# A change to a kernel

A Trainium2 kernel in raw Bass. Each change is traced through the code before it is run; then its result is given, and at the end why.

## The inputs

The reference program's inputs, by name, type and shape:

~~~text
L0_attn_a_x: float32 [4, 1024, 128]
L0_attn_a_W_DQ: float32 [128, 32]
L0_attn_a_W_UQ: float32 [32, 128]
L0_attn_a_W_QR: float32 [32, 64]
L0_attn_a_W_DKV: float32 [128, 32]
L0_attn_a_W_UK: float32 [32, 128]
L0_attn_a_W_UV: float32 [32, 128]
L0_attn_a_W_KR: float32 [128, 4]
L0_attn_a_W_O: float32 [128, 128]
L0_attn_b_Wc_down: float32 [128, 64]
L0_attn_b_Wq_up: float32 [64, 128]
L0_attn_b_Wkv_up: float32 [64, 16]
L0_attn_b_Wc_proj: float32 [128, 128]
L0_ffn_w_gate: int32 [384, 128]
L0_ffn_w_up: int32 [384, 128]
L0_ffn_w_down: int32 [128, 384]
L1_attn_a_Wl: float32 [32, 128]
L1_attn_a_bl: float32 [32]
L1_attn_a_Wb: float32 [32, 128]
L1_attn_a_Wc: float32 [128, 32]
L1_attn_a_Dp: float32 [128]
L1_attn_b_Wq: float32 [128, 128]
L1_attn_b_bq: float32 [128]
L1_attn_b_Wk: float32 [128, 128]
L1_attn_b_bk: float32 [128]
L1_attn_b_Wv: float32 [128, 128]
L1_attn_b_bv: float32 [128]
L1_attn_b_Wa: float32 [1, 128]
L1_attn_b_ba: float32 [1]
L1_attn_b_Wb: float32 [1, 128]
L1_attn_b_bb: float32 [1]
L1_attn_b_Wg: float32 [128, 128]
L1_attn_b_bg: float32 [128]
L1_attn_b_Wo: float32 [128, 128]
L1_attn_b_bo: float32 [128]
L1_ffn_scale: float32 [128]
L1_ffn_gate_w: float32 [16, 128]
L1_ffn_gate_b: float32 [16]
L1_ffn_mlp1_w: float32 [16, 256, 128]
L1_ffn_mlp1_b: float32 [16, 256]
L1_ffn_mlp2_w: float32 [16, 128, 128]
L1_ffn_mlp2_b: float32 [16, 128]
~~~

## The kernel

This version passes the check below. Parts that the changes do not touch are left out, as marked.

~~~python
from contextlib import ExitStack
import numpy as np
import concourse.bass as bass
from concourse import mybir
F32 = mybir.dt.float32
BF16 = mybir.dt.bfloat16
I32 = mybir.dt.int32
ALU = mybir.AluOpType
ACT = mybir.ActivationFunctionType
AX_X = mybir.AxisListType.X
P = 128
B, S, D = 4, 1024, 128
TOK = B * S
NT = TOK // P
TB = S // P
GW = 512
NG = TOK // GW
GT = GW // P
H, DH, DR = 16, 8, 4
HG = H // 4
LAT_A, LAT_B = 32, 64
HID = 384
HC = HID // P
NS = 32
E, TOPK = 16, 4
# ... lines 26 to 33 left out
class Stage:
    def __init__(self, nc, name):
        self.nc, self.name, self.ctx, self.sems = nc, name, ExitStack(), []
# ... lines 37 to 43 left out
    def sb(self, name, shape, dt=F32):
        return self.ctx.enter_context(self.nc.sbuf_tensor(f"{self.name}_{name}", shape, dt))
    def ps(self, name, shape, dt=F32):
        return self.ctx.enter_context(self.nc.psum_tensor(f"{self.name}_{name}", shape, dt))
    def sem(self, name):
        self.sems.append(self.nc.alloc_semaphore(f"{self.name}_{name}"))
        return self.sems[-1]
    def block(self):
        return self.ctx.enter_context(self.nc.Block())
def spread(ap, n):
    return ap.rearrange("p (a o) -> p a o", o=1).to_broadcast([ap.shape[0], ap.shape[1], n])
EACH = [(g, g + 1) for g in range(NG)]
LATE = [(0, NG // 2), (NG // 2, NG - 1), (NG - 1, NG)]
MOST = [(0, NG - 2), (NG - 2, NG)]
class NormTail:
    def __init__(self, st, X, XnT, C, banks, batches=EACH, gain=None, turned=None, across=False):
        self.X, self.XnT, self.C, self.banks, self.batches, self.gain = X, XnT, C, banks, batches, gain
        self.kinds = 1 if gain is None else 2
        self.across = across
# ... lines 63 to 74 left out
        self.s_xn = [st.sem("t_xn0"), st.sem("t_xn1")]
        self.s_turn = st.sem("t_turn")
        self.s_out = st.sem("t_out")
# ... lines 78 to 86 left out
    def tile(self, g, i):
        return i * TB + g if self.across else g * GT + i
    def tiles(self, b):
        return slice(self.batches[b][0] * GT, self.batches[b][1] * GT)
    def batch(self, g):
        return next(b for b, (lo, hi) in enumerate(self.batches) if lo <= g < hi)
# ... lines 93 to 126 left out
    def centre_act(self, act, g, prepared, some=range(GT)):
        act.wait_ge(self.s_shifts, prepared)
        if g >= 2:
            act.wait_ge(self.s_turn, g - 1)
        for i in some:
            t = g * GT + i
            act.activation(self.xn[:, g % 2, i, :], self.X[:, self.tile(g, i), :], ACT.Identity, bias=self.shifts[:, t:t + 1],
                           scale=self.rstd[:, self.kinds - 1, t:t + 1]).then_inc(self.s_xn[g % 2], 1)
    def centre(self, engine, g):
        engine.wait_ge(self.s_rstd, self.batch(g) + 1)
        if g >= 2:
            engine.wait_ge(self.s_turn, g - 1)
        for i in range(GT):
            t = g * GT + i
# ... lines 141 to 146 stand in the diff
        for i in range(GT):
            t = g * GT + i
            x = self.X[:, self.tile(g, i), :]
            act.activation(x, x, ACT.Identity, bias=self.more[:, 1, t:t + 1],
                           scale=self.more[:, 0, t:t + 1]).then_inc(self.s_keep, 1)
    def turn(self, pe, g):
        pe.wait_ge(self.s_xn[g % 2], GT * (g // 2 + 1))
        if g >= self.banks:
            pe.wait_ge(self.s_out, g - self.banks + 1)
# ... lines 156 to 158 left out
    def out(self, act, g):
        act.wait_ge(self.s_turn, g + 1)
        if self.across:
# ... lines 162 to 164 left out
        src = self.turned[:, g % self.banks, :, :]
        if self.gain is None:
            act.copy(dst, src).then_inc(self.s_out, 1)
        else:
# ... lines 169 to 174 stand in the diff
def load_x(nc, x_in, consts, X, XnT, C, GWT, w_gate, w_up, w_down):
    scale = float(np.float32(1.0 / 127.0))
    tables = [n for n in consts if n in C]
    with Stage(nc, "load") as st:
        raw = st.sb("raw", [P, 3, HC, P], I32)
        wide = st.sb("wide", [P, 3, HC, P])
        turned = st.ps("turned", [P, 3, GW])
        tail = NormTail(st, X, XnT, C, 2)
# ... lines 183 to 190 left out
        block = st.block()
        @block.sync
        def _(sp):
            sp.dma_start(C["ident"][:, :], consts["ident"]).then_inc(ident, 16)
            src = x_in.rearrange("b (t p) d -> p (b t) d", p=P)
            for g in range(NG):
                sp.dma_start(X[:, g * GT:(g + 1) * GT, :], src[:, g * GT:(g + 1) * GT, :]).then_inc(s_x[g], 16)
            sp.dma_start(raw[:, 0, :, :], w_gate.rearrange("(c p) d -> p c d", p=P)).then_inc(s_w, 16)
            sp.dma_start(raw[:, 1, :, :], w_up.rearrange("(c p) d -> p c d", p=P)).then_inc(s_w, 16)
            sp.dma_start(raw[:, 2, :, :], w_down.rearrange("p (c h) -> p c h", c=HC)).then_inc(s_w, 16)
            for name in tables:
                if name != "ident":
                    sp.dma_start(C[name][:, :], consts[name]).then_inc(done, 16)
        @block.tensor
        def _(pe):
            pe.wait_ge(ident, 16)
            for g in range(NG):
                tail.turn(pe, g)
            for k in range(3):
                pe.wait_ge(s_wide, k + 1)
                for c in range(HC):
                    mm = pe.transpose(turned[:, k, c * P:(c + 1) * P], wide[:, k, c, :], C["ident"][:, :])
                mm.then_inc(s_turn, 1)
        @block.scalar
        def _(act):
            tail.root(act, 0)
            for g in range(NG):
                if g + 1 < NG:
                    tail.root(act, g + 1)
                tail.out(act, g)
            for k in range(3):
                act.wait_ge(s_turn, k + 1)
                src = turned[:, k, 0:HC * P].rearrange("p (c n) -> p c n", c=HC)
                act.copy(GWT.turned[:, k, :, :], src).then_inc(s_wT, 1)
# ... lines 225 to 242 left out
def gated_mlp(nc, name, X, XnT, C, GWT):
    with Stage(nc, name) as st:
        act_g = st.sb("act_g", [P, 2, GW])
        hidden = st.sb("hidden", [P, 2, HC, GW])
        gate = st.ps("gate", [P, 2, GW])
        up = st.ps("up", [P, 2, GW])
        down = st.ps("down", [P, 2, GT, P])
        tail = NormTail(st, X, XnT, C, 2, LATE)
# ... lines 251 to 258 left out
        block = st.block()
# ... lines 260 to 304 left out
        def _(pool):
            for g in range(NG // 2):
                tail.centre(pool, g)
        @block.vector
        def _(dve):
            def add(g):
# ... lines 311 to 343 left out
    return sum(w for _, _, w in SEGMENTS[k])
class Scratch:
    def __init__(self, nc, name, shared=False):
        def dram(n, shape, dt=BF16):
            return nc.dram_tensor(f"{name}_{n}", shape, dt, kind="Internal").ap()
        if shared:
            self.qc = dram("qc", (PARTS, ITS, 4 * DH, S))
            self.kc = dram("kc", (PARTS, ITS, DH, S))
            self.mx = dram("mx", (PARTS, ITS, 4, S))
class RotaryScratch:
    def __init__(self, nc, name):
        def dram(n, shape):
            return nc.dram_tensor(f"{name}_{n}", shape, F32, kind="Internal").ap()
        self.q, self.k = dram("q", (B, H, ROWS_A, S)), dram("k", (B, H, DH, S))
        self.kr = dram("kr", (B, HG, DR, S))
# ... lines 359 to 399 left out
        block = st.block()
# ... lines 401 to 516 left out
DIAG, MIXED = (0, 3), 2
QUADS = [[(k, k * P, P) for k in range(4)],
# ... lines 519 to 535 left out
        s_exp = st.sem("exp")
# ... lines 537 to 543 left out
        block = st.block()
# ... lines 545 to 547 left out
        def _(sp):
            for u in range(2):
                sp.sem_inc(s_load[u], 16 * nload)
            with sp.Fori(1, LAST + 1) as r:
                for u in range(2):
                    it = r * 2 + u
                    sp.wait_ge(s_scores, it * (2 * NQ) - 2 * NQ)
                    load(sp, Q, K, it, u, s_load[u])
        @block.gpsimd
        def _(pool):
            pool.memset(Vs[:, :, :, :, :], 0.0).then_inc(s_set, 1)
            pool.wait_ge(s_set, 1)
            pool.memset(Vs[:, :, :, :, DH:DH + 1], 1.0).then_inc(s_set, 1)
            pool.wait_ge(s_set, 2)
            with pool.Fori(0, ITS // 2) as r:
                for u in range(2):
                    it = r * 2 + u
                    pool.wait_ge(s_high, it + 1)
                    src = V[:, bass.ds(it, 1), :, :].squeeze(1).rearrange("p k (j d) -> p k j d", j=4)
                    pool.tensor_copy(Vs[:, u, :, :, 0:DH], src).then_inc(s_vs, 1)
# ... lines 568 to 679 left out
        wo = st.sb("wo", [P, D])
# ... lines 681 to 686 left out
        tail = NormTail(st, X, XnT, C, 2)
# ... lines 688 to 695 left out
        block = st.block()
        @block.sync
        def _(sp):
            sp.dma_start(wo[:, :], w_o).then_inc(s_w, 16)
# ... lines 700 to 798 left out
def attention_a(nc, name, X, XnT, C, W):
    scratch = RotaryScratch(nc, name)
    with ExitStack() as ctx:
        V = ctx.enter_context(nc.sbuf_tensor(f"{name}_V", [P, ITS, TB, 4 * DH], F32))
        Q = ctx.enter_context(nc.sbuf_tensor(f"{name}_Q", [P, 2, S], F32))
        K = ctx.enter_context(nc.sbuf_tensor(f"{name}_K", [P, 2, S], F32))
# ... lines 805 to 821 left out
def project_b(nc, name, XnT, C, W, scratch, V):
    with Stage(nc, name) as st:
# ... lines 824 to 832 left out
        p_w = st.ps("p_w", [P, 2, GW])
# ... lines 834 to 844 left out
        s_out = [st.sem("out0"), st.sem("out1")]
# ... lines 846 to 848 left out
        block = st.block()
# ... lines 850 to 868 left out
        def _(pool):
            for g in range(NG):
                u = g % 2
                for w in range(2):
                    n = rows[w]
                    pool.wait_ge(s_p2, g * 2 + w + 1)
                    pool.tensor_tensor(parts[0:n, u, w, 2, :], rest[0:n, u, w, :], parts[0:n, u, w, 1, :],
                                       ALU.subtract).then_inc(s_p3, 1)
# ... lines 877 to 916 left out
        def _(dve):
            for g in range(NG):
# ... lines 919 to 928 left out
                src = p_v[:, u, :, 0:DH].rearrange("p (o i) e -> p o i e", o=1).to_broadcast([P, HG, GT, DH])
# ... lines 930 to 935 left out
BLOCKS = [[(k, k * P, P) for k in range(4)],
# ... lines 937 to 947 left out
def attend_shared(nc, name, V, OT, C, scale, load, nload, mx):
    with Stage(nc, name) as st:
        Q = st.sb("Q", [QC + PARTS, 2, 4, S], BF16)
        K = st.sb("K", [QC + PARTS, 2, 1, S], BF16)
# ... lines 952 to 957 left out
        M = st.sb("M", [P, 4 * TB])
# ... lines 959 to 971 left out
        s_exp = st.sem("exp")
# ... lines 973 to 985 left out
        block = st.block()
# ... lines 987 to 1017 left out
        def _(pool):
# ... lines 1019 to 1024 left out
            with pool.Fori(0, ITS // 2) as r:
                for u in range(2):
                    it = r * 2 + u
                    pool.wait_ge(s_sum, it * NB + SU0 - NB)
                    src = V[:, bass.ds(it, 1), :, :].squeeze(1)
                    pool.tensor_copy(Vs[:, u, :, 0:DH], src).then_inc(s_vs, 1)
        @block.tensor
        def _(pe):
            def four(table):
                return table[:, :].rearrange("p (a n) -> p a n", a=1).to_broadcast([P, 4, P])
            def make_scores(it, u, i, h):
                pe.wait_ge(s_exp, it * (2 * NB) + (2 * i + h + 1))
                if i in NEAR:
                    for m in (2 * h, 2 * h + 1):
                        kb, q0, w = BLOCKS[i][m]
# ... lines 1040 to 1073 left out
            def sum_values(it, u, p, some_rows):
# ... lines 1075 to 1080 left out
                for n, (i, m) in enumerate(SUM_ORDER[p]):
                    if n and n == len(SUM_ORDER[p]) // 2:
                        some_rows(1)
                    kb, q0, w = BLOCKS[i][m]
# ... lines 1085 to 1171 left out
        def _(dve):
# ... lines 1173 to 1191 left out
            def split(it):
                dve.wait_ge(s_turned, it + 1)
                dve.tensor_scalar(neg[:, :], rows[0:4 * TB, NR - 1, 0:P], -1.0, None, ALU.mult).then_inc(s_split, 1)
                src = neg
                for i in range(PARTS):
                    dve.wait_ge(s_split, it * NSTEP + (2 * i + 1))
                    dve.tensor_copy(parts[:, i, :], src[:, :]).then_inc(s_split, 1)
                    if i < PARTS - 1:
                        dve.wait_ge(s_split, it * NSTEP + (2 * i + 2))
                        dve.tensor_tensor(rest[:, :], src[:, :], parts[:, i, :], ALU.subtract).then_inc(s_split, 1)
                        src = rest
# ... lines 1203 to 1217 left out
def attention_b(nc, name, X, XnT, C, W):
    scratch = Scratch(nc, name, shared=True)
    with ExitStack() as ctx:
        V = ctx.enter_context(nc.sbuf_tensor(f"{name}_V", [P, ITS, TB, DH], F32))
# ... lines 1222 to 1234 left out
FAR = -3.0e38
class Experts:
    def __init__(self, nc, ctx):
        def sb(n, shape, dt=F32):
            return ctx.enter_context(nc.sbuf_tensor(f"experts_{n}", shape, dt))
        self.w1T = sb("w1T", [P, E, P])
        self.w2T = sb("w2T", [P, E, P])
        self.b1 = sb("b1", [P, E])
# ... lines 1243 to 1249 stand in the diff
        wc = st.sb("wc", [P, B, NS])
        wide = st.sb("wide", [P, B, P])
# ... lines 1252 to 1259 left out
        p_w = st.ps("p_w", [P, GW])
        z = st.ps("z", [P, 2, GW])
# ... lines 1262 to 1267 stand in the diff
        s_raw = [st.sem("raw0"), st.sem("raw1")]
        s_zero = st.sem("zero")
# ... lines 1270 to 1273 left out
        s_bu = st.sem("bu")
        s_lam = st.sem("lam")
        s_scan = st.sem("scan")
        s_small = st.sem("small")
        s_few = st.sem("few")
# ... lines 1279 to 1283 left out
        block = st.block()
        @block.sync
        def _(sp):
            sp.dma_start(wl[:, 0, :], W['Wl']).then_inc(s_w, 16)
            sp.dma_start(wl[:, 1, :], W['Wb']).then_inc(s_w, 16)
            sp.dma_start(raw[:, 0, :, :], M['mlp1_w'].rearrange("e (i s) h -> s i e h", s=2)[0]).then_inc(s_raw[0], 16)
            sp.dma_start(raw[:, 1, :, :], M['mlp2_w'].rearrange("e i h -> i e h")).then_inc(s_raw[1], 16)
            tail.load_gain(sp)
            sp.dma_start(b1raw[:, :], M['mlp1_b']).then_inc(s_e, 16)
            sp.dma_start(gw[:, :], M['gate_w']).then_inc(s_e, 16)
            sp.dma_start(EX.b2[:, :], M['mlp2_b']).then_inc(s_e, 16)
            sp.dma_start(EX.gb[:, :], M['gate_b'].rearrange("(o e) -> o e", o=1).to_broadcast([P, E])).then_inc(s_e, 16)
        @block.gpsimd
# ... lines 1297 to 1302 stand in the diff
                if n == 0:
                    pe.wait_ge(s_lam, 1)
# ... lines 1305 to 1330 left out
            for c in range(TB):
# ... lines 1332 to 1337 left out
                for b in range(B):
                    t0 = b * S + c * P
                    mm = pe.matmul(y[:, c % 2, b, :], XnT[:, t0:t0 + P], diag[:, :], start=False, stop=True,
# ... lines 1341 to 1355 stand in the diff
            act.dma_start(bl[:, :], W['bl'].rearrange("(o n q) -> o n q", o=1, q=1).to_broadcast([B, NS, 1])).then_inc(s_bl, 16)
            act.dma_start(dp[:, :], W['Dp'].rearrange("(p o) -> p o", o=1)).then_inc(s_bl, 16)
            def keep_expert(n):
                act.wait_ge(s_eturn, n + 1)
                e = (n % (N // 2)) * GT
                dst = (EX.w1T, EX.w2T)[n // (N // 2)]
# ... lines 1362 to 1365 left out
            act.activation(lam[:, :], z[:, :, :].rearrange("p h n -> p (h n)"), ACT.Sigmoid,
                           bias=bl[:, 0:1]).then_inc(s_lam, 1)
# ... lines 1368 to 1379 stand in the diff
            dve.tensor_copy(wlT[:, :, :], p_w[:, 0:2 * NS].rearrange("p (k n) -> p k n", k=2)).then_inc(s_wT, 1)
            dve.wait_ge(s_zero, 1)
            for b in range(B):
                rows = slice(b * NS, (b + 1) * NS)
                dve.tensor_copy(wide[rows, b, :], p_w[rows, P:2 * P]).then_inc(s_wide, 1)
            dve.wait_ge(s_bl, 32)
            dve.tensor_scalar(diag[:, :], C["ident"][:, :], dp[:, 0:1], None, ALU.mult).then_inc(s_wide, 1)
            dve.wait_ge(s_bu, 1)
            dve.wait_ge(s_lam, 1)
            dve.tensor_tensor_scan(states[:, :], lam[:, :], bu[:, :], 0.0, ALU.mult, ALU.add).then_inc(s_scan, 1)
            for g in range(NG):
                dve.wait_ge(s_y, g + 1)
                xt = X[:, :, :].rearrange("p (b c) d -> p b c d", b=B)[:, :, g, :]
                dve.tensor_tensor(xt, y[:, g % 2, :, :], xt, ALU.add).then_inc(s_res, 1)
                dve.wait_ge(s_res, g + 1)
                tail.stats(dve, g)
# ... lines 1396 to 1487 stand in the diff
        turned = st.ps("turned", [P, 1, GT, P])
        tail = NormTail(st, X, XnT, C, 1, MOST, turned=turned) if result is None else None
        stored = st.sem("stored") if result is not None else None
# ... lines 1491 to 1495 left out
        s_sum = st.sem("sum")
        s_turn = st.sem("turn")
# ... lines 1498 to 1506 stand in the diff
        ROOT_AT = (NG - 2) * E + 9
        OWN = 2
        block = st.block()
        if result is not None:
            @block.sync
            def _(sp):
                dst = result.rearrange("b (t p) d -> p (b t) d", p=P)
                for g in range(NG):
                    tiles = slice(g * GT, (g + 1) * GT)
                    sp.wait_ge(s_sum, E * (g + 1))
                    sp.dma_start(dst[:, tiles, :], X[:, tiles, :]).then_inc(stored, 16)
                sp.wait_ge(stored, 16 * NG)
        @block.tensor
        def _(pe):
            def up(n):
# ... lines 1522 to 1524 left out
                pe.matmul(h[:, n % 2, :], EX.w1T[:, e, :], XnT[:, g * GW:(g + 1) * GW], start=True,
                          stop=True).then_inc(s_h, 1)
            def down(n):
# ... lines 1528 to 1531 left out
                for i in range(GT):
                    mm = pe.matmul(y[:, n % RING, i, :], glu[:, n % RING, i * P:(i + 1) * P], EX.w2T[:, e, :],
# ... lines 1534 to 1539 stand in the diff
                    mm = pe.transpose(turned[0:E, 0, i, :], routes[:, g * GT + i, :], C["ident"][:, :])
                mm.then_inc(s_turn, 1)
            def bias(g):
                pe.wait_ge(s_slot, g + 1)
                if g:
                    pe.wait_ge(s_start, g)
                for i in range(GT):
                    mm = pe.matmul(y_bias[:, i, :], r_slot[:, g % 2, i * P:(i + 1) * P], EX.b2[:, :], start=True,
                                   stop=True)
# ... lines 1549 to 1561 stand in the diff
                    bias(g + 1)
# ... lines 1563 to 1569 left out
        def _(act):
            def copy_slot(g):
                act.wait_ge(s_turn, g + 1)
                if g >= 2:
# ... lines 1574 to 1586 stand in the diff
                    tail.root(act, 0)
                if n in CENTRE_AT:
                    tail.centre_act(act, CENTRE_AT[n], 1, range(GT // 2))
                if n - 1 in CENTRE_AT:
                    tail.centre_act(act, CENTRE_AT[n - 1], 1, range(GT // 2, GT))
# ... lines 1592 to 1599 left out
        def _(dve):
            def limit(n):
# ... lines 1602 to 1604 left out
                dve.tensor_scalar(limited[:, n % RING, :], h[:, n % 2, :], EX.b1[:, n % E:n % E + 1], LIMIT,
                                  ALU.add, ALU.min).then_inc(s_lim, 1)
            def weigh(n):
                g, e = divmod(n, E)
                dve.wait_ge(s_y, n + 1)
                if n >= RING:
# ... lines 1611 to 1628 stand in the diff
                    dve.wait_ge(s_sum, E * g)
# ... lines 1630 to 1635 left out
            for n in range(N - OWN, N):
# ... lines 1637 to 1639 left out
                dve.tensor_tensor(xt, xt, part[:, n % RING, :, :], ALU.add).then_inc(s_sum, 1)
# ... lines 1641 to 1648 left out
        def _(pool):
            for n in range(N - OWN):
                g, e = divmod(n, E)
                pool.wait_ge(s_part, n + 1)
                if e == 0:
                    pool.wait_ge(s_start, g + 1)
                if n:
                    pool.wait_ge(s_sum, n)
                xt = X[:, g * GT:(g + 1) * GT, :]
                pool.tensor_tensor(xt, xt, part[:, n % RING, :, :], ALU.add).then_inc(s_sum, 1)
NCH = S // P
LEVELS = 7
PROJ = 3 * P + 2
# ... lines 1662 to 1668 left out
def delta_project(nc, name, X, XnT, C, W, Kt, Vt, Gt, qT, wo, cols):
    with Stage(nc, name) as st:
# ... lines 1671 to 1673 left out
        bias = st.sb("bias", [P, PROJ])
# ... lines 1675 to 1683 left out
        p_w = st.ps("p_w", [P, 2, GT, P])
        GH = GT // 2
# ... lines 1686 to 1695 left out
        s_gate = st.sem("gate")
# ... lines 1697 to 1699 left out
        s_inv = st.sem("inv")
        s_K = st.sem("K")
        s_V = st.sem("V")
        s_X = st.sem("X")
# ... lines 1704 to 1709 left out
        block = st.block()
        def across(w):
            return w.rearrange("(o n) -> o n", o=1).to_broadcast([P, w.shape[0]])
        @block.sync
        def _(sp):
            for i, n in enumerate(names):
                sp.dma_start(raw[:, i, :], W[n]).then_inc(s_w, 16)
            sp.dma_start(bias[:, 0:P], across(W['bk'])).then_inc(s_b, 16)
            sp.dma_start(bias[:, P:2 * P], across(W['bv'])).then_inc(s_b, 16)
            sp.dma_start(bias[:, 2 * P:3 * P], across(W['bg'])).then_inc(s_b, 16)
# ... lines 1720 to 1777 left out
        def _(pool):
# ... lines 1779 to 1786 left out
                pool.tensor_tensor(Kt[:, tiles, :], found[:, tiles, 0:P], spread(cols["inv"][:, tiles], P),
                                   ALU.mult).then_inc(s_K, 1)
            pool.wait_ge(s_b, 16 * 9)
            for g in range(NG):
                xt = X[:, g * GT:(g + 1) * GT, :]
                more = bo[:, :].rearrange("p (o n) -> p o n", o=1).to_broadcast([P, GT, P])
# ... lines 1793 to 1799 left out
        def _(dve):
# ... lines 1801 to 1805 left out
            more = bias[:, :].rearrange("p (o n) -> p o n", o=1).to_broadcast([P, GH, PROJ])
            def take(g, h):
                dve.wait_ge(s_all, 2 * g + h + 1)
                dve.tensor_tensor(found[:, g * GT + GH * h:g * GT + GH * (h + 1), :],
                                  p_all[:, GH * h:GH * (h + 1), 0:PROJ], more, ALU.add).then_inc(s_found, 1)
# ... lines 1811 to 1831 left out
            dve.tensor_scalar(tmp[:, 2, :], tmp[:, 1, :], 1.0, None, ALU.add).then_inc(s_fin, 1)
            last = slice((NG - 1) * GT, NT)
            dve.wait_ge(s_inv, 2)
            dve.tensor_tensor(Kt[:, last, :], found[:, last, 0:P], spread(cols["inv"][:, last], P), ALU.mult).then_inc(s_K, 1)
            dve.wait_ge(s_act, 2)
            dve.scalar_tensor_tensor(out=cols["la"][:, :], in0=z, scalar=0.0, in1=tmp[:, 3, :], op0=ALU.min,
                                     op1=ALU.subtract).then_inc(s_fin, 1)
def delta_invert(nc, name, C, Kt, cols, TT, WT, LT):
    LANES = 4
# ... lines 1841 to 1848 stand in the diff
        s_lad = [st.sem(f"lad{v}") for v in range(LANES)]
        s_bgk = [st.sem(f"bgk{v}") for v in range(LANES)]
# ... lines 1851 to 1858 left out
        block = st.block()
# ... lines 1860 to 1963 left out
                    dve.tensor_tensor(lad[v][:, :, :], mask("after"), each(cols["la"], r, v), ALU.mult).then_inc(s_lad[v], 1)
# ... lines 1965 to 1981 left out
def delta_scan(nc, name, C, Kt, Vt, Gt, qT, cols, TT, WT, LT):
    with Stage(nc, name) as st:
# ... lines 1984 to 1997 left out
        s_ps = st.sem("ps")
# ... lines 1999 to 2003 left out
        s_st = st.sem("st")
# ... lines 2005 to 2008 left out
        block = st.block()
# ... lines 2010 to 2016 left out
        def _(pool):
            def gate(c):
# ... lines 2019 to 2023 left out
                pool.tensor_tensor(kd[:, c % 2, :, :], at(Kt, c), each(cols["after"], c), ALU.mult).then_inc(s_kd, 1)
# ... lines 2025 to 2082 left out
        def _(act):
            for c in range(NCH):
                act.wait_ge(s_pu, c + 1)
                if c:
                    act.wait_ge(s_put, c)
                act.copy(U[:, :, :], p_u[:, :, :]).then_inc(s_u, 1)
                act.wait_ge(s_put, c + 1)
                if c:
                    act.wait_ge(s_pp, c)
                act.copy(UT[:, :, :], p_ut[:, :, :]).then_inc(s_ut, 1)
        @block.vector
        def _(dve):
# ... lines 2095 to 2107 left out
            for c in range(NCH):
# ... lines 2109 to 2111 left out
                dve.tensor_tensor(o1[:, c % 2, :, :], p_o1[:, :, :], each(cols["upto"], c), ALU.mult).then_inc(s_o1, 1)
# ... lines 2113 to 2116 left out
                dve.tensor_tensor(ST[:, :, :], p_st[:, :, :], STd[:, :, :], ALU.add).then_inc(s_st, 1)
                dve.wait_ge(s_ps, c + 1)
                dve.wait_ge(s_sd, c + 1)
                dve.tensor_tensor(Ss[:, :, :], p_s[:, :, :], Sd[:, :, :], ALU.add).then_inc(s_s, 1)
                if c:
# ... lines 2122 to 2133 stand in the diff
        s_res = st.sem("res")
        block = st.block()
        @block.sync
        def _(sp):
# ... lines 2138 to 2146 stand in the diff
                    for i in range(GT):
                        mm = pe.transpose(turned[:, g % 2, i, :], Gt[:, g * GT + i, :], C["ident"][:, :])
                    mm.then_inc(s_turn, 1)
                if 1 <= g <= NG:
# ... lines 2151 to 2154 left out
                    for i in range(GT):
                        mm = pe.matmul(y[:, h % 2, i, :], gT[:, h % 2, i, :], wo[:, :], start=True, stop=True)
                    mm.then_inc(s_y, 1)
        @block.scalar
        def _(act):
            for g in range(NG):
                act.wait_ge(s_turn, g + 1)
                if g >= 2:
                    act.wait_ge(s_y, g - 1)
# ... lines 2164 to 2182 stand in the diff
                dve.wait_ge(s_y, g + 1)
                xt = X[:, g * GT:(g + 1) * GT, :]
                dve.tensor_tensor(xt, y[:, g % 2, :, :], xt, ALU.add).then_inc(s_res, 1)
                dve.wait_ge(s_res, g + 1)
                tail.stats(dve, g)
# ... lines 2188 to 2199 stand in the diff
        cols = {n: sb(n, [P, NT]) for n in ("la", "beta", "inv", "upto", "after", "whole")}
        wo = sb("wo", [P, P])
        Kt, Vt, Gt = (sb(n, [P, NT, P]) for n in ("K", "V", "G"))
        qT = sb("qT", [P, TOK])
        delta_project(nc, f"{name}p", X, XnT, C, W, Kt, Vt, Gt, qT, wo, cols)
        WT, LT = (sb(n, [P, NT, P]) for n in ("WT", "LT"))
# ... lines 2206 to 2212 stand in the diff
          'L0_ffn_w_gate', 'L0_ffn_w_up', 'L0_ffn_w_down',
          'L1_attn_a_Wl', 'L1_attn_a_bl', 'L1_attn_a_Wb', 'L1_attn_a_Wc', 'L1_attn_a_Dp',
# ... lines 2215 to 2217 left out
          'L1_ffn_scale', 'L1_ffn_gate_w', 'L1_ffn_gate_b', 'L1_ffn_mlp1_w', 'L1_ffn_mlp1_b',
# ... lines 2219 to 2241 left out
STAGES = "afbfsmdm"
def build(nc, I, consts, out):
    with ExitStack() as ctx:
        X = ctx.enter_context(nc.sbuf_tensor("X", [P, NT, D], F32))
        C = {n: ctx.enter_context(nc.sbuf_tensor(f"c_{n}", list(a.shape), F32)) for n, a in consts.items()
             if n not in ("turn_c", "turn_s")}
        XnT = ctx.enter_context(nc.sbuf_tensor("XnT", [P, TOK], F32))
# ... lines 2249 to 2253 left out
        EX = None
        for n, s in enumerate(STAGES):
            if s == "a":
                W = {n: I[f'L0_attn_a_{n}'] for n in ('W_DQ', 'W_UQ', 'W_QR', 'W_DKV', 'W_UK', 'W_UV', 'W_KR', 'W_O')}
                W["turn_c"], W["turn_s"] = consts["turn_c"], consts["turn_s"]
                attention_a(nc, f"attn{n}", X, XnT, C, W)
            if s == "b":
                W = {n: I[f'L0_attn_b_{n}'] for n in ('Wc_down', 'Wq_up', 'Wkv_up', 'Wc_proj')}
                attention_b(nc, f"attn{n}", X, XnT, C, W)
            if s == "s":
# ... lines 2264 to 2278 stand in the diff
                    gate_ctx.close()
def kernel(**inputs):
# ... lines 2281 to 2295 left out
~~~

## The check

Each version is built for the chip and then run in the instruction-level simulator with its race detector on. The run must end, and the outputs must be finite and agree with the reference within bounds. A version can fail by a data race, a semaphore race, a deadlock, NaN or inf, wrong values, a read of memory that it has not written, or a refusal by the build. The simulator fills memory that was never written with NaN and refuses most reads of bytes that still belong to an earlier tile.

## Change 1, to the kernel above

~~~diff
--- before.py
+++ after.py
@@ -141,6 +141,14 @@
             engine.tensor_scalar(self.xn[:, g % 2, i, :], self.X[:, self.tile(g, i), :], self.mv[:, t, 0:1],
                                  self.rstd[:, self.kinds - 1, t:t + 1], ALU.subtract,
                                  ALU.mult).then_inc(self.s_xn[g % 2], 1)
+    def keep_pool(self, pool, g):
+        pool.wait_ge(self.s_more, 2 * (self.batch(g) + 1))
+        pool.wait_ge(self.s_xn[g % 2], GT * (g // 2 + 1))
+        for i in range(GT):
+            t = g * GT + i
+            x = self.X[:, self.tile(g, i), :]
+            pool.tensor_scalar(x, x, self.more[:, 0, t:t + 1], self.more[:, 1, t:t + 1], ALU.mult,
+                               ALU.add).then_inc(self.s_keep, 1)
     def keep(self, act, g):
         act.wait_ge(self.s_more, 2 * (self.batch(g) + 1))
         act.wait_ge(self.s_xn[g % 2], GT * (g // 2 + 1))
@@ -169,6 +177,55 @@
             if g == 0:
                 act.wait_ge(self.s_gcol, 1)
             act.mul(dst, src, self.gcol[:, 1:2]).then_inc(self.s_out, 1)
+class Gates:
+    def __init__(self, nc, ctx):
+        def sb(n, shape):
+            return ctx.enter_context(nc.sbuf_tensor(f"gates_{n}", shape, F32))
+        self.gates = sb("gates", [P, NT, E + 8])
+        self.best = sb("best", [P, NT, 8])
+        self.weight = sb("weight", [P, NT, E])
+    def begin(self, st, tail, XnT, EX, logits):
+        self.tail, self.XnT, self.EX, self.logits = tail, XnT, EX, logits
+        self.diff = st.sb("g_diff", [P, NT, E])
+        self.s_far = st.sem("g_far")
+        self.s_log = st.sem("g_log")
+        self.s_gate = st.sem("g_gate")
+        self.s_best = st.sem("g_best")
+        self.s_diff = st.sem("g_diff")
+        self.s_exp = st.sem("g_exp")
+        self.s_four = st.sem("g_four")
+    def group(self, t, g):
+        if self.tail.across:
+            return t.rearrange("p (b c) e -> p b c e", b=B)[:, :, g, :]
+        return t[:, g * GT:(g + 1) * GT, :]
+    def pad(self, pool):
+        pool.memset(self.gates[:, :, E:E + 8], FAR).then_inc(self.s_far, 1)
+    def score(self, pe, g):
+        pe.wait_ge(self.tail.s_out, g + 1)
+        for i in range(GT):
+            t = self.tail.tile(g, i)
+            mm = pe.matmul(self.logits[:, t * E:(t + 1) * E], self.XnT[:, t * P:(t + 1) * P], self.EX.gwT[:, :],
+                           start=True, stop=True)
+        mm.then_inc(self.s_log, 1)
+    def take(self, dve, g):
+        dve.wait_ge(self.s_log, g + 1)
+        gb = self.EX.gb[:, :].rearrange("p (o e) -> p o e", o=1).to_broadcast([P, GT, E])
+        src = self.group(self.logits.rearrange("p (t e) -> p t e", e=E), g)
+        dve.tensor_tensor(self.group(self.gates[:, :, 0:E], g), src, gb, ALU.add).then_inc(self.s_gate, 1)
+    def sort(self, dve, g):
+        dve.wait_ge(self.s_gate, g + 1)
+        for i in range(GT):
+            t = self.tail.tile(g, i)
+            dve.max(self.best[:, t, :], self.gates[:, t, 0:E]).then_inc(self.s_best, 1)
+    def compare(self, dve):
+        dve.wait_ge(self.s_best, NT)
+        dve.tensor_tensor(self.diff[:, :, :], self.gates[:, :, 0:E], self.best[:, :, 0:1].to_broadcast([P, NT, E]),
+                          ALU.subtract).then_inc(self.s_diff, 1)
+        dve.wait_ge(self.s_diff, 1)
+        dve.memset(self.best[:, :, TOPK:8], FAR).then_inc(self.s_four, 1)
+    def raise_all(self, act):
+        act.wait_ge(self.s_diff, 1)
+        act.activation(self.weight[:, :, :], self.diff[:, :, :], ACT.Exp).then_inc(self.s_exp, 1)
 class GateWeights:
     def __init__(self, nc, ctx):
         self.turned = ctx.enter_context(nc.sbuf_tensor("gate_weights", [P, 3, HC, P], F32))
@@ -1243,7 +1300,7 @@
         self.b2 = sb("b2", [E, P])
         self.gwT = sb("gwT", [P, E])
         self.gb = sb("gb", [P, E])
-def recurrence(nc, name, X, XnT, C, W, gain, M, EX):
+def recurrence(nc, name, X, XnT, C, W, gain, M, EX, gates):
     with Stage(nc, name) as st:
         wl = st.sb("wl", [NS, 2, P])
         wlT = st.sb("wlT", [P, 2, NS])
@@ -1262,6 +1319,7 @@
         bu = st.ps("bu", [P, S])
         y = st.ps("y", [P, 2, B, P])
         tail = NormTail(st, X, XnT, C, 1, gain=gain, across=True)
+        gates.begin(st, tail, XnT, EX, bu[:, 0:GW])
         s_w = st.sem("w")
         s_bl = st.sem("bl")
         s_e = st.sem("e")
@@ -1297,6 +1355,9 @@
         def _(pool):
             pool.memset(wide[:, :, :], 0.0).then_inc(s_zero, 1)
             tail.set_gain(pool)
+            gates.pad(pool)
+            for g in range(NG - 1):
+                tail.keep_pool(pool, g)
         @block.tensor
         def _(pe):
             def turn_expert(n):
@@ -1341,15 +1402,22 @@
                                    skip_group_check=True)
                 mm.then_inc(s_y, 1)
                 turn_expert(c)
-                if c == TB - 1:
+                if c == 1:
                     pe.wait_ge(s_e, 64)
                     pe.transpose(p_w[:, 0:E], b1raw[:, :].rearrange("e (i s) -> e s i", s=2)[:, 0, :],
                                  C["ident"][0:E, 0:E])
                     pe.transpose(p_w[:, E:2 * E], gw[:, :], C["ident"][0:E, 0:E]).then_inc(s_small, 1)
                 if c >= 2:
                     tail.turn(pe, c - 2)
+                if c >= 4:
+                    if c == 4:
+                        pe.wait_ge(s_few, 2)
+                    gates.score(pe, c - 4)
             for g in range(NG - 2, NG):
                 tail.turn(pe, g)
+                gates.score(pe, g - 2)
+            for g in range(NG - 2, NG):
+                gates.score(pe, g)
         @block.scalar
         def _(act):
             act.dma_start(wc[:, :, :], W['Wc'].rearrange("d (o n) -> d o n", o=1).to_broadcast([P, B, NS])).then_inc(s_w, 16)
@@ -1368,12 +1436,15 @@
             for g in range(NG):
                 keep_expert(g)
                 tail.root(act, g)
+                if g >= 1:
+                    tail.centre_act(act, g - 1, g)
                 if g >= 2:
                     tail.out(act, g - 2)
-                    tail.keep(act, g - 2)
-            for g in range(NG - 2, NG):
-                tail.out(act, g)
-                tail.keep(act, g)
+            tail.out(act, NG - 2)
+            tail.centre_act(act, NG - 1, NG)
+            tail.out(act, NG - 1)
+            tail.keep(act, NG - 1)
+            gates.raise_all(act)
         @block.vector
         def _(dve):
             dve.wait_ge(s_turn, 1)
@@ -1396,92 +1467,33 @@
                 tail.shift(dve, g)
                 if g:
                     tail.invert(dve, g - 1)
-                    tail.centre(dve, g - 1)
                     tail.prepare(dve, g - 1)
+                if g == 2:
+                    dve.wait_ge(s_small, 1)
+                    dve.tensor_copy(EX.b1[:, :], p_w[:, 0:E]).then_inc(s_few, 1)
+                    dve.tensor_copy(EX.gwT[:, :], p_w[:, E:2 * E]).then_inc(s_few, 1)
+                if g >= 5:
+                    gates.take(dve, g - 5)
+                if g >= 6:
+                    gates.sort(dve, g - 6)
             tail.invert(dve, NG - 1)
-            tail.centre(dve, NG - 1)
             tail.prepare(dve, NG - 1)
-            dve.wait_ge(s_small, 1)
-            dve.tensor_copy(EX.b1[:, :], p_w[:, 0:E]).then_inc(s_few, 1)
-            dve.tensor_copy(EX.gwT[:, :], p_w[:, E:2 * E]).then_inc(s_few, 1)
-def route(nc, name, XnT, C, EX, routes):
-    with Stage(nc, name) as st:
-        gates = st.sb("gates", [P, NT, E + 8])
-        rest_g = st.sb("rest_g", [P, NT, E + 8])
-        best = st.sb("best", [P, NT, 8])
-        taken = st.sb("taken", [P, NT, E])
-        diff = st.sb("diff", [P, NT, E])
-        weight = st.sb("weight", [P, NT, E])
-        kept = st.sb("kept", [P, NT, E])
-        total = st.sb("total", [P, NT])
-        inv = st.sb("inv", [P, NT])
-        logits = st.ps("logits", [P, B, GW])
-        s_far = st.sem("far")
-        s_log = st.sem("log")
-        s_gate = st.sem("gate")
-        s_best = st.sem("best")
-        s_four = st.sem("four")
-        s_left = st.sem("left")
-        s_diff = st.sem("diff")
-        s_exp = st.sem("exp")
-        s_step = st.sem("step")
-        block = st.block()
-        @block.gpsimd
-        def _(pool):
-            pool.memset(gates[:, :, E:E + 8], FAR).then_inc(s_far, 1)
-        @block.tensor
-        def _(pe):
-            for b in range(B):
-                for i in range(TB):
-                    t = b * TB + i
-                    mm = pe.matmul(logits[:, b, i * E:(i + 1) * E], XnT[:, t * P:(t + 1) * P], EX.gwT[:, :],
-                                   start=True, stop=True)
-                mm.then_inc(s_log, 1)
-        @block.scalar
-        def _(act):
-            act.wait_ge(s_diff, 1)
-            act.activation(weight[:, :, :], diff[:, :, :], ACT.Exp).then_inc(s_exp, 1)
-        @block.vector
-        def _(dve):
-            gb = EX.gb[:, :].rearrange("p (o e) -> p o e", o=1).to_broadcast([P, TB, E])
-            for b in range(B):
-                t = slice(b * TB, (b + 1) * TB)
-                dve.wait_ge(s_log, b + 1)
-                src = logits[:, b, 0:TB * E].rearrange("p (t e) -> p t e", e=E)
-                dve.tensor_tensor(gates[:, t, 0:E], src, gb, ALU.add).then_inc(s_gate, 1)
-                if b:
-                    dve.wait_ge(s_gate, b)
-                    for i in range((b - 1) * TB, b * TB):
-                        dve.max(best[:, i, :], gates[:, i, 0:E]).then_inc(s_best, 1)
-            dve.wait_ge(s_gate, B)
-            for i in range((B - 1) * TB, NT):
-                dve.max(best[:, i, :], gates[:, i, 0:E]).then_inc(s_best, 1)
-            dve.wait_ge(s_best, NT)
-            dve.tensor_tensor(diff[:, :, :], gates[:, :, 0:E], best[:, :, 0:1].to_broadcast([P, NT, E]),
-                              ALU.subtract).then_inc(s_diff, 1)
-            dve.memset(best[:, :, TOPK:8], FAR).then_inc(s_four, 1)
-            dve.wait_ge(s_four, 1)
-            dve.wait_ge(s_far, 1)
-            for t in range(NT):
-                dve.match_replace(rest_g[:, t, :], best[:, t, :], gates[:, t, :], FAR).then_inc(s_left, 1)
-            dve.wait_ge(s_left, NT)
-            dve.tensor_scalar(taken[:, :, :], rest_g[:, :, 0:E], FAR, None, ALU.is_equal).then_inc(s_step, 1)
-            dve.wait_ge(s_step, 1)
-            dve.wait_ge(s_exp, 1)
-            dve.tensor_tensor(kept[:, :, :], weight[:, :, :], taken[:, :, :], ALU.mult).then_inc(s_step, 1)
-            dve.wait_ge(s_step, 2)
-            dve.reduce_sum(total[:, :], kept[:, :, :], AX_X).then_inc(s_step, 1)
-            dve.wait_ge(s_step, 3)
-            dve.reciprocal(inv[:, :], total[:, :]).then_inc(s_step, 1)
-            dve.wait_ge(s_step, 4)
-            dve.tensor_tensor(routes[:, :, :], kept[:, :, :], spread(inv[:, :], E), ALU.mult).then_inc(s_step, 1)
-def experts(nc, name, X, XnT, C, EX, routes, result=None):
+            for g in range(NG - 5, NG):
+                gates.take(dve, g)
+                gates.sort(dve, g - 1)
+            gates.sort(dve, NG - 1)
+            gates.compare(dve)
+def experts(nc, name, X, XnT, C, EX, gates, routes, result=None):
     with Stage(nc, name) as st:
         RING = 4
         limited = st.sb("limited", [P, RING, GW])
         glu = st.sb("glu", [P, RING, GW])
         part = st.sb("part", [P, RING, GT, P])
         r_slot = st.sb("r_slot", [E, 2, GW])
+        others = st.sb("others", [P, 2, GT, E + 8])
+        taken = st.sb("taken", [P, 2, GT, E])
+        total = st.sb("total", [P, 2, GT])
+        inv = st.sb("inv", [P, 2, GT])
         h = st.ps("h", [P, 2, GW])
         y = st.ps("y", [P, RING, GT, P])
         y_bias = st.ps("y_bias", [P, GT, P])
@@ -1498,9 +1510,12 @@
         s_slot = st.sem("slot")
         s_bias = st.sem("bias")
         s_start = st.sem("start")
+        s_left = st.sem("left")
+        s_pick = st.sem("pick")
+        s_route = st.sem("route")
         N = NG * E
-        TURN_AT, BIAS_AT, START_AT = 2, 5, 8
-        STATS_AT = 5
+        TURN_AT, BIAS_AT, START_AT = 4, 7, 10
+        STATS_AT, PICK_AT = 5, 11
         FIRST = (NG - 2) * E + 12
         CENTRE_AT = {FIRST + (2, 3)[c > 2] * c - (0, 2)[c > 2]: c for c in range(NG - 2)} if tail else {}
         TAIL_AT = {n + 2: c for n, c in CENTRE_AT.items()}
@@ -1534,6 +1549,7 @@
                                    start=True, stop=True)
                 mm.then_inc(s_y, 1)
             def turn_routes(g):
+                pe.wait_ge(s_route, g + 1)
                 if g:
                     pe.wait_ge(s_slot, g)
                 for i in range(GT):
@@ -1549,13 +1565,15 @@
                 mm.then_inc(s_bias, 1)
             up(0)
             up(1)
-            turn_routes(0)
-            bias(0)
             for n in range(N):
                 g, e = divmod(n, E)
                 if n + 2 < N:
                     up(n + 2)
                 down(n)
+                if n == 1:
+                    turn_routes(0)
+                if n == 2:
+                    bias(0)
                 if e == TURN_AT and g + 1 < NG:
                     turn_routes(g + 1)
                 if e == BIAS_AT and g + 1 < NG:
@@ -1574,13 +1592,14 @@
                     act.wait_ge(s_bias, g - 1)
                 src = turned[0:E, 0, :, :].rearrange("p i n -> p (i n)")
                 act.copy(r_slot[:, g % 2, :], src).then_inc(s_slot, 1)
-            copy_slot(0)
             for n in range(N):
                 g, e = divmod(n, E)
                 act.wait_ge(s_lim, n + 1)
                 if n >= RING:
                     act.wait_ge(s_y, n - RING + 1)
                 act.activation(glu[:, n % RING, :], limited[:, n % RING, :], ACT.Gelu_apprx_sigmoid).then_inc(s_glu, 1)
+                if n == 2:
+                    copy_slot(0)
                 if e == TURN_AT + 1 and g + 1 < NG:
                     copy_slot(g + 1)
                 if tail and n == ROOT_AT:
@@ -1611,18 +1630,40 @@
                     dve.wait_ge(s_sum, n - RING + 1)
                 r = routes[:, g * GT:(g + 1) * GT, e:e + 1].to_broadcast([P, GT, P])
                 dve.tensor_tensor(part[:, n % RING, :, :], y[:, n % RING, :, :], r, ALU.mult).then_inc(s_part, 1)
+            def pick(g):
+                t, u = slice(g * GT, (g + 1) * GT), g % 2
+                for i in range(GT):
+                    dve.match_replace(others[:, u, i, :], gates.best[:, g * GT + i, :], gates.gates[:, g * GT + i, :],
+                                      FAR).then_inc(s_left, 1)
+                dve.wait_ge(s_left, GT * (g + 1))
+                dve.scalar_tensor_tensor(taken[:, u, :, :], others[:, u, :, 0:E], FAR, gates.weight[:, t, :], ALU.is_equal,
+                                         ALU.mult).then_inc(s_pick, 1)
+                dve.wait_ge(s_pick, 3 * g + 1)
+                dve.reduce_sum(total[:, u, :], taken[:, u, :, :], AX_X).then_inc(s_pick, 1)
+                dve.wait_ge(s_pick, 3 * g + 2)
+                dve.reciprocal(inv[:, u, :], total[:, u, :]).then_inc(s_pick, 1)
+                dve.wait_ge(s_pick, 3 * g + 3)
+                dve.tensor_tensor(routes[:, t, :], taken[:, u, :, :], spread(inv[:, u, :], E), ALU.mult).then_inc(s_route, 1)
             def start(g):
                 dve.wait_ge(s_bias, g + 1)
                 xt = X[:, g * GT:(g + 1) * GT, :]
                 dve.tensor_tensor(xt, y_bias[:, :, :], xt, ALU.add).then_inc(s_start, 1)
             limit(0)
             limit(1)
-            start(0)
+            pick(0)
             for n in range(N):
                 g, e = divmod(n, E)
                 if n + 2 < N:
                     limit(n + 2)
+                if e == 0:
+                    dve.wait_ge(s_route, g + 1)
                 weigh(n)
+                if n == 2:
+                    start(0)
+                if n == 3:
+                    pick(1)
+                if e == PICK_AT and g + 2 < NG:
+                    pick(g + 2)
                 if e == START_AT and g + 1 < NG:
                     start(g + 1)
                 if tail and e == STATS_AT and g:
@@ -1841,8 +1882,8 @@
     with Stage(nc, name) as st:
         def lanes(n):
             return [st.sb(f"{n}{v}", [P, B, P]) for v in range(LANES)]
-        kb, kT, kbT, lad, gt, step = map(lanes, ("kb", "kT", "kbT", "lad", "gt", "step"))
-        bgk = kT
+        kb, kT, kbT, lad, gt = map(lanes, ("kb", "kT", "kbT", "lad", "gt"))
+        bgk, step = kT, kbT
         A = [st.ps(f"bankA{v}", [P, B, P]) for v in range(LANES)]
         Bk = [st.ps(f"bankB{v}", [P, B, P]) for v in range(LANES)]
         s_kb = [st.sem(f"kb{v}") for v in range(LANES)]
@@ -2122,12 +2163,14 @@
                     gather(c - 1)
             weigh(NCH - 1)
             gather(NCH - 1)
-def delta_out(nc, name, X, XnT, Gt, C, wo, gain):
+def delta_out(nc, name, X, XnT, Gt, C, wo, gain, EX, gates):
     with Stage(nc, name) as st:
         gT = st.sb("gT", [P, 2, GT, P])
         turned = st.ps("turned", [P, 2, GT, P])
         y = st.ps("y", [P, 2, GT, P])
+        logits = st.ps("logits", [P, GW])
         tail = NormTail(st, X, XnT, C, 2, gain=gain)
+        gates.begin(st, tail, XnT, EX, logits[:, :])
         s_turn = st.sem("turn")
         s_gT = st.sem("gT")
         s_y = st.sem("y")
@@ -2138,9 +2181,11 @@
             tail.load_gain(sp)
         @block.tensor
         def _(pe):
-            for g in range(NG + 4):
-                if g >= 4:
+            for g in range(NG + 5):
+                if 4 <= g < NG + 4:
                     tail.turn(pe, g - 4)
+                if g >= 5:
+                    gates.score(pe, g - 5)
                 if g < NG:
                     if g >= 2:
                         pe.wait_ge(s_gT, g - 1)
@@ -2164,19 +2209,25 @@
                 act.copy(gT[:, g % 2, :, :], turned[:, g % 2, :, :]).then_inc(s_gT, 1)
                 if g >= 2:
                     tail.root(act, g - 2)
+                if g >= 3:
+                    tail.centre_act(act, g - 3, g - 2)
                 if g >= 4:
                     tail.out(act, g - 4)
-                    tail.keep(act, g - 4)
             for g in range(NG - 2, NG):
                 tail.root(act, g)
+                tail.centre_act(act, g - 1, g)
                 tail.out(act, g - 2)
-                tail.keep(act, g - 2)
+            tail.centre_act(act, NG - 1, NG)
             for g in range(NG - 2, NG):
                 tail.out(act, g)
-                tail.keep(act, g)
+            tail.keep(act, NG - 1)
+            gates.raise_all(act)
         @block.gpsimd
         def _(pool):
             tail.set_gain(pool)
+            gates.pad(pool)
+            for g in range(NG - 1):
+                tail.keep_pool(pool, g)
         @block.vector
         def _(dve):
             for g in range(NG):
@@ -2188,12 +2239,19 @@
                 tail.shift(dve, g)
                 if g:
                     tail.invert(dve, g - 1)
-                    tail.centre(dve, g - 1)
                     tail.prepare(dve, g - 1)
+                if g >= 4:
+                    gates.take(dve, g - 4)
+                if g >= 5:
+                    gates.sort(dve, g - 5)
             tail.invert(dve, NG - 1)
-            tail.centre(dve, NG - 1)
             tail.prepare(dve, NG - 1)
-def delta_rule(nc, name, X, XnT, C, W, gain):
+            for g in range(NG - 4, NG):
+                gates.take(dve, g)
+                gates.sort(dve, g - 1)
+            gates.sort(dve, NG - 1)
+            gates.compare(dve)
+def delta_rule(nc, name, X, XnT, C, W, gain, EX, gates):
     with ExitStack() as ctx:
         def sb(n, shape):
             return ctx.enter_context(nc.sbuf_tensor(f"{name}_{n}", shape, F32))
@@ -2206,7 +2264,7 @@
         TT = XnT
         delta_invert(nc, f"{name}i", C, Kt, cols, TT, WT, LT)
         delta_scan(nc, f"{name}r", C, Kt, Vt, Gt, qT, cols, TT, WT, LT)
-        delta_out(nc, f"{name}o", X, XnT, Gt, C, wo, gain)
+        delta_out(nc, f"{name}o", X, XnT, Gt, C, wo, gain, EX, gates)
 INPUTS = ['L0_attn_a_x', 'L0_attn_a_W_DQ', 'L0_attn_a_W_UQ', 'L0_attn_a_W_QR', 'L0_attn_a_W_DKV',
           'L0_attn_a_W_UK', 'L0_attn_a_W_UV', 'L0_attn_a_W_KR', 'L0_attn_a_W_O',
           'L0_attn_b_Wc_down', 'L0_attn_b_Wq_up', 'L0_attn_b_Wkv_up', 'L0_attn_b_Wc_proj',
@@ -2264,15 +2322,15 @@
                 W = {n: I[f'L1_attn_a_{n}'] for n in ('Wl', 'bl', 'Wb', 'Wc', 'Dp')}
                 M = {n: I[f'L1_ffn_{n}'] for n in ('gate_w', 'gate_b', 'mlp1_w', 'mlp1_b', 'mlp2_w', 'mlp2_b')}
                 EX = Experts(nc, ctx)
-                recurrence(nc, f"scan{n}", X, XnT, C, W, I['L1_ffn_scale'], M, EX)
+                gates = Gates(nc, ctx)
+                recurrence(nc, f"scan{n}", X, XnT, C, W, I['L1_ffn_scale'], M, EX, gates)
             if s == "m":
                 with nc.sbuf_tensor(f"routes{n}", [P, NT, E], F32) as routes:
-                    route(nc, f"route{n}", XnT, C, EX, routes)
-                    experts(nc, f"moe{n}", X, XnT, C, EX, routes, out if n + 1 == len(STAGES) else None)
+                    experts(nc, f"moe{n}", X, XnT, C, EX, gates, routes, out if n + 1 == len(STAGES) else None)
             if s == "d":
                 W = {n: I[f'L1_attn_b_{n}'] for n in ('Wq', 'bq', 'Wk', 'bk', 'Wv', 'bv', 'Wa', 'ba', 'Wb', 'bb',
                                                       'Wg', 'bg', 'Wo', 'bo')}
-                delta_rule(nc, f"delta{n}", X, XnT, C, W, I['L1_ffn_scale'])
+                delta_rule(nc, f"delta{n}", X, XnT, C, W, I['L1_ffn_scale'], EX, gates)
             if s == "f":
                 gated_mlp(nc, f"mlp{n}", X, XnT, C, GWT)
                 if "f" not in STAGES[n + 1:]:
~~~

### Trace

1. Hunks in order.
- NormTail gains `keep_pool`: X in place, `more`, `s_more`, `s_xn`, `s_keep`.
- New class `Gates`: SBUF gates, best, weight, diff; seven semaphores; a `logits` PSUM view.
- `recurrence`: logits are `bu[:, 0:GW]`, pool pads and keeps, PE transposes the small tables at c == 1 and scores, ScalarE centres, VectorE takes and sorts.
- `route` is removed; `experts` gets others, taken, total, inv, `pick`, `s_left`, `s_pick`, `s_route`, and new positions 4, 7, 10, 11.
- `delta_invert`: `step` becomes an alias of `kbT`.
- `delta_out`: a one-bank logits tensor and the same gate work. `build` passes `gates` along.

2. `keep_pool` writes X while `centre_act` reads X. Can the write come early? It waits `s_xn[g % 2]` at `GT * (g // 2 + 1)`. For g=0 that is 4, for g=6 it is 16 on semaphore 0, so all four ScalarE reads of that group have completed. `s_more` at 2(g+1) covers the scalars. Pool keeps groups 0..6 and ScalarE keeps group 7, on disjoint tiles. Both increment `s_keep`; no printed line waits on it. The operands are SBUF only, legal for GpSimd.

3. `centre_act(act, g - 1, g)` waits `s_shifts` at g. Its increments sit in left-out lines; the experts' tail already uses the method after preparation. Whether the gain branch also fills `shifts` cannot be read here.

4. Does the recurrence order deadlock? PE at c does y(c), turn(c-2), score(c-4). turn(2) at c=4 needs centre_act(2), in ScalarE trip 3, which needs VectorE prepare(2) in trip 3 and y(3): issued earlier. score(0) at c=4 needs `s_out` 1, made in ScalarE trip 2. VectorE take(0) at g=5 needs score(0) from c=4. End: out(6), centre 7, out(7) against turn(6), score(4), turn(7), score(5), score(6), score(7): turn(7) needs `s_out` 7, from out(6), which precedes centre 7. No cycle. The wait for `s_few` 2 at c=4 is met by VectorE at g=2, whose `s_small` comes from c=1.

5. Does score overwrite live `bu`? The scan reads all 1024 columns. score(0) waits `s_out` 1, which follows out(0), turn(0), centring, preparation and VectorE's statistics of group 0, issued after `wait_ge(s_res, 1)`. The residual needs y, and y needs the scan's states; the printed chain is long but its start lies in left-out lines. On VectorE itself the scan precedes all of this. The scan's reads have ended.

6. PSUM bank sharing in the logits. `bu[:, 0:GW]` is 512 fp32, 2 KiB, one bank. `score` writes columns t*16 to t*16+16 of it; `take` reads strided columns of the same bank on all 128 partitions. `take(g)` waits `s_log` at g+1, which orders it after score(g). Does anything hold score(g+1) until take(g) ends? `score` waits only `tail.s_out` at g+2. Example in recurrence: VectorE trip 5 issues take(0) after shift(5), invert(4), prepare(4). PE at c=5 does y(5), turn(3), score(1). turn(3) needs centre_act(3), which needs prepare(3) from VectorE trip 4; score(1) needs out(1), ScalarE trip 3. Neither depends on anything in VectorE trip 5 or later. y(6), which could wait on a residual, comes after score(1). So score(1) and take(0) are unordered.

7. Does a later wait close it? Next, take(1) at trip 6 against score(2) at c=6: score(2) needs turn(4), hence prepare(4) in trip 5, issued before take(0) of the same trip. So score(2) is not even ordered after take(0) through that preparation. At the end, takes 3..7 run beside score(5), score(6), score(7). `s_gate`, the semaphore that take itself increments, is waited on by VectorE's sort alone. The pair therefore stays open: a TensorE write and a VectorE read on one bank and all four quadrants. The Trainium skill's PSUM page says disjoint columns of the same bank and quadrant still collide, and that the guard must be by bank. The removed `route` used `[P, B, GW]`, a bank for each b, and took bank b while PE wrote bank b+1.

8. `delta_out` repeats it. `logits` is `[P, GW]`, one bank. PE trip g+2 runs turn(g-2), score(g-3) before y(g+1). VectorE trip g runs take(g-4) after prepare(g-1). turn(g-2) needs only prepare(g-2) from trip g-1. For g=5, score(2) in PE trip 7 is unordered with take(1). PSUM there totals turned 2, y 2, logits 1, plus the tail's 2: it fits.

9. Gates data. `compare` waits `s_best` 32, and the memset of `best[:, :, 4:8]` waits `s_diff` 1, so its WAW with `dve.max` is closed. `weight` comes from `diff` after `s_diff`. The padding is written by pool in the same stage and first read in the next one. `across` tiles use i*8+g in score, sort and `group` alike.

10. `experts` start-up. pick(0) waits `s_left` 4, `s_pick` 1, 2, 3 and raises `s_route` to 1. PE: turn_routes(0) after down(1), bias(0) after down(2); ScalarE copies slot 0 after glu(2), which needs limit(2), issued at VectorE n=0. start(0) comes at n=2, before weigh(4) first waits `s_sum` 1. pick(1) at n=3 precedes turn_routes(1) at n=4. pick(7) falls at g=5, e=11, before group 7. The slots u are reused two groups later, after `s_pick` and `s_route` waits. This ordering closes.

11. `step = kbT` in `delta_invert`: the waits between PE's last read of `kbT` and the first write of `step` are left out, so nothing is concluded. It frees 4 lanes of 2 KiB, against 6 KiB for Gates. The `p_w` move to c == 1 depends on `turn_expert`'s target, left out also.

12. Weighing: deadlock, values and space show no printed fault. The found fault is the shared logits bank, met first in the recurrence, where PE writes scores of a later group while VectorE takes an earlier one with no semaphore back to PE. The forecast is a PSUM bank conflict reported as a data race; the remaining doubt is whether disjoint columns are flagged.

Verdict before the run: it fails with a data race (chance of passing: 34 in 100).

### Result

The version failed with a data race.

~~~text
PsumBankConflict: PSUM bank conflict (core 0): DVE READ(scan4_bu) and the earlier PE WRITE(scan4_bu) both use PSUM bank 3, partitions 0-31, and nothing orders them: the earlier instruction is PE instruction #6708 and engine DVE is only synchronized with PE instructions through #6696.
Prior Instruction I-8220 :  PE Matmult out=[dt.float32@scan4_bu_set+400:[[1024, 128], [1, 16]]] in=[dt.float32@experts_gwT_set:[[16, 128], [1, 16]], dt.float32@XnT_set+3200:[[4096, 128], [1, 128]]] start_tensor_calc=True stop_tensor_calc=True tile_size=(128, 128) tile_position=(0, 0)  update:S[scan4_g_log]++1
Current Instruction I-8546 : DVE TensorTensor wait:S[scan4_g_log]>=1 out=[dt.float32@gates_gates_set:[[768, 128], [192, 4], [1, 16]]] in=[dt.float32@scan4_bu_set:[[1024, 128], [128, 4], [1, 16]], dt.float32@experts_gb_set:[[16, 128], [0, 4], [1, 16]]] op=AluOpType.add  update:S[scan4_g_gate]++1
~~~

## Trying a fix

Step 6 found this fault. Matmult #6708 writes `scan4_bu_set+400`: t = 25, the last matmul of `score(1)`. I-8546 waits `s_log` 1, so it is `take(0)`. `score` must wait for the previous take through `s_gate`; that one place also mends `delta_out`.

~~~diff
--- before.py
+++ after.py
@@ -203,4 +203,6 @@
     def score(self, pe, g):
         pe.wait_ge(self.tail.s_out, g + 1)
+        if g:
+            pe.wait_ge(self.s_gate, g)
         for i in range(GT):
             t = self.tail.tile(g, i)
~~~

Scores and takes now alternate on the bank. The new risk is a deadlock: `score(1)` at c == 5 needs `take(0)` in VectorE trip 5, which needs y(5), issued before it. In `delta_out`, `score(j)` in PE trip j + 5 needs `take(j - 1)`, whose residual y(j + 3) leaves PE in trip j + 4 while the loop lasts. Both ends also drain. The `kbT` alias, which rests on left-out waits, remains the chief doubt. Chance of passing: 77 in 100.

The patched version passed the check.

The patched version passes, not run on a chip. The wait in `score` cures the fault in both stages: each group's scores start only after the previous take has read the bank. PE's later instructions, such as y(6) after `score(1)` in the recurrence, stand behind the wait as well. It gives up the overlap of `score(g + 1)` with `take(g)`, and keeps the rest of the change. The pass bears out the drain at both ends. It reports nothing on the `kbT` alias, which no run tested alone.

## Why change 1 failed

The rule is on the Trainium skill's PSUM page: guard PSUM by bank × quadrant, not by address, so disjoint columns give no protection. Before the change, `route` gave each b a bank of its own in `[P, B, GW]`, and no bank was written again after its take, so no wait back to PE was needed. On a chip, the page reports `PSUM_COLLISION` and wrong data for readers when the two overlap.

The trace in hindsight. Step 6 decided it, naming the reported pair, and step 7 added that `s_gate` is waited on by VectorE's sort alone. The result settles the doubt in step 12: disjoint columns of one bank are flagged. Step 8's repeat in `delta_out` was not run to a message; the patched version removes it with the same wait, since both stages use `score`. Steps 3, 5 and 11 rested partly on left-out lines. The patched version keeps those parts of the change, and the check reports nothing there.

To carry over. When a change makes PE write group results into one PSUM tensor while VectorE or ScalarE drains earlier groups, count the banks and quadrants, not the columns. Then look for a wait on PE that follows, directly or through another engine, the drain of the group last in that bank and quadrant.
